# A change to a kernel

A Trainium2 kernel in Tile for eight cores. Each change is traced through the code before it is run; then its result is given, and at the end why.

## The inputs

From the reference program:

~~~python
kernel_name = 'mk_early_fusion_d1_tok_img768_r4_aaea8b'
~~~

The reference program's inputs, by name, type and shape, before any split over the cores:

~~~text
x: bfloat16 [8, 3, 96, 96]
txt: bfloat16 [8, 128, 192]
L0_tok_proj_w: bfloat16 [192, 768]
L0_tok_proj_b: bfloat16 [192]
L0_tok_pos_embed: bfloat16 [1, 36, 192]
L0_attn_e: bfloat16 [2, 512, 192]
L0_attn_p: bfloat16 [2, 512, 192]
L0_attn_ln_w: bfloat16 [192]
L0_attn_W_qk: bfloat16 [12, 192]
L0_attn_W_o: bfloat16 [192, 2304]
L0_attn_wte: bfloat16 [50257, 192]
L0_ffn_ln_w: bfloat16 [192]
L0_ffn_w_router: bfloat16 [192, 16]
L0_ffn_wi: bfloat16 [16, 192, 768]
L0_ffn_wo: bfloat16 [16, 768, 192]
~~~

## The kernel

This version passes the check below.

~~~python
import math
import concourse.bass as bass
from concourse import mybir
C8 = ("core_a", "core_b", "hbm")
BF = mybir.dt.bfloat16
F16 = mybir.dt.float16
F32 = mybir.dt.float32
ALU = mybir.AluOpType
ACTF = mybir.ActivationFunctionType
AX = mybir.AxisListType.X
E = 192
H = 12
NEXP = 16
V = 50257
NW = 9408
G8 = [list(range(8))]
EPS1, EPS2 = 1e-5, 1e-6
def input_shard_spec():
    return {
        "x": (C8, None, None, None),
        "txt": (C8, None, None),
        "L0_attn_W_o": (None, C8),
        "L0_attn_wte": (None, C8),
        "L0_ffn_wi": (C8, None, None),
        "L0_ffn_wo": (C8, None, None),
    }
def kernel(tc, ins, outs):
    nc = tc.nc
    out = outs[0]
    V_, A_, P_, T_, S_ = nc.vector, nc.scalar, nc.gpsimd, nc.tensor, nc.sync
    with tc.sbuf_pool(name="sb", bufs=1) as sb, tc.psum_pool(name="pw_", bufs=3) as pw_, tc.psum_pool(name="ps_", bufs=3) as ps_, tc.psum_pool(name="pa_", bufs=2) as pa_:
        ms = tc.manual_schedule()
        ms.__enter__()
        def st(shape, dt, name):
            return sb.tile(shape, dt, name=name)
        def ps(shape, dt, name, tag="w"):
            return {"w": pw_, "s": ps_, "a": pa_}[tag].tile(shape, dt, name=name, tag=tag)
        wsrc = st([128, 480], BF, "wsrc")
        def warm(n, tag="s"):
            junk = ps([128, 480], F32, "junk", tag)
            for i in range(n):
                T_.matmul(junk[:], ones[:], wsrc[:], start=True, stop=True)
        xs = st([48, 6, 96], BF, "xs")
        H_b = st([128, E], BF, "hb")
        rows = st([13, E], BF, "rows")
        rows_f = st([1, E], BF, "rows_f")
        pw = st([96, 2, 768], BF, "pw")
        wo_n = st([96, 2, 288], BF, "wo_n")
        pos = st([36, E], BF, "pos")
        pb = st([1, E], BF, "pb")
        rt = st([96, 2, NEXP], BF, "rt")
        lnf_row = st([128, E], BF, "lnf_row")
        def xload(q, c):
            q.dma_start(out=xs[16 * c : 16 * c + 16], in_=ins["x"][0, c].rearrange("(h q) w -> q h w", q=16))
        wte = ins["L0_attn_wte"][:].rearrange("r c -> (r c)")
        wt = st([128, NW], BF, "wt")
        wtv = wte[0 : 128 * NW].rearrange("(p f) -> p f", p=128)
        NWC = [0, 2400, 4800, 7200, NW]
        def wload(i):
            return S_.dma_start(out=wt[:, NWC[i] : NWC[i + 1]], in_=wtv[:, NWC[i] : NWC[i + 1]])
        xload(S_, 0)
        xload(A_, 1)
        xload(S_, 2)
        P_.dma_start(out=rows[0:12, :], in_=ins["L0_attn_W_qk"][:, :])
        A_.dma_start(out=pw[:], in_=ins["L0_tok_proj_w"][:].rearrange("(j p) d -> p j d", p=96))
        S_.dma_start(out=H_b[:], in_=ins["txt"][0])
        A_.preload_act_table_set("natural_log_exp_and_others")
        P_.dma_start(out=rows[12:13, :], in_=ins["L0_attn_ln_w"][:].unsqueeze(0))
        S_.dma_start(out=wo_n[:], in_=ins["L0_attn_W_o"][:].rearrange("(j p) d -> p j d", p=96))
        S_.dma_start(out=pos[:], in_=ins["L0_tok_pos_embed"][0])
        S_.dma_start(out=pb[:], in_=ins["L0_tok_proj_b"][:].unsqueeze(0))
        wload(0)
        S_.dma_start(out=rows_f[:], in_=ins["L0_ffn_ln_w"][:].unsqueeze(0))
        S_.dma_start(out=rt[:], in_=ins["L0_ffn_w_router"][:].rearrange("(k p) e -> p k e", p=96))
        wload(1)
        ones = st([128, 128], BF, "ones")
        V_.memset(ones[:], 1.0)
        V_.memset(wsrc[:], 0.0)
        warm(7)
        ident = st([128, 128], BF, "ident")
        P_.affine_select(ident[:], ones[:], pattern=[[-1, 128]], compare_op=ALU.is_equal, fill=0.0, base=0, channel_multiplier=1)
        epsc = st([128, 3], F32, "epsc")
        for i, v in enumerate((1e-10 / (1 + EPS1), 1e-5, 1e-11 / (1 + EPS2))):
            V_.memset(epsc[:, i : i + 1], v)
        zeros = st([128, 128], BF, "zeros")
        V_.memset(zeros[:], 0.0)
        mask = st([128, 128], BF, "mask")
        P_.affine_select(mask[:], zeros[:], pattern=[[-1, 128]], compare_op=ALU.is_ge, fill=-1e30, base=0, channel_multiplier=1)
        nreg = st([128, 2], F32, "nreg")
        P_.iota(nreg[:], pattern=[[36, 2]], base=1, channel_multiplier=1, allow_small_or_imprecise_dtypes=True)
        V_.reciprocal(nreg[:], nreg[:])
        vA = st([96, 2, 128], BF, "vA")
        P_.memset(vA[:], 0.0)
        PB = st([128, 6, 384], BF, "PB")
        P_.memset(PB[:, :, 164:220], 0.0)
        PAn = st([36, 6, 128], BF, "PAn")
        P_.memset(PAn[:], 0.0)
        for c in (164, 219):
            P_.memset(PB[:, :, c : c + 1], 1.0)
        for c in (36, 91):
            P_.memset(PAn[:, :, c : c + 1], 1.0)
        cols = st([96, 2, 13], F32, "cols")
        w2 = st([96, 2, H], F32, "w2")
        lnAs = st([96, 2], F32, "lnAs")
        def small_rows(part):
            if part == 0:
                rps = small_rows.t = ps([96, 2, 14], BF, "rps")
                for k in range(2):
                    T_.transpose(rps[:, k, 0:13], rows[:, k * 96 : k * 96 + 96], ident[0:13, 0:13])
                return
            A_.copy(cols[:], small_rows.t[:, :, 0:13])
            P_.tensor_mul(w2[:], cols[:, :, 0:H], cols[:, :, 12:13].to_broadcast([96, 2, H]))
            P_.tensor_scalar(lnAs[:], cols[:, :, 12], float((1 + EPS1) ** -0.5), None, ALU.mult)
        xhT = st([96, 2, 164], BF, "xhT")
        vT = st([96, 2, 128], BF, "vT")
        qw = st([96, 2, H, 164], BF, "qw")
        def stats(src, n, dst, name):
            s6 = st([128, 6], F32, "s6" + name)
            V_.bn_stats(s6[0:n], src)
            if name == "a0":
                ln_evac(1, 128)
            V_.bn_aggr(dst, s6[0:n])
        ln = {}
        def ln_stats(c, n, src):
            mv = st([128, 2], F32, f"mv{c}")
            stats(src, n, mv[0:n], f"a{c}")
            rs = st([128, 1], F32, f"rs{c}")
            A_.activation(rs[0:n], mv[0:n, 1:2], ACTF.Ln, bias=epsc[0:n, 0:1])
            A_.activation(rs[0:n], rs[0:n], ACTF.Exp, scale=-0.5)
            ln[c] = (mv, rs)
        def ln_norm(c, n, src):
            mv, rs = ln[c]
            xh = ln[c] = st([128, E], BF, f"xh{c}")
            V_.tensor_scalar(xh[0:n], src, mv[0:n, 0:1], rs[0:n], ALU.subtract, ALU.mult)
        def ln_trans(c, n):
            xh = ln[c]
            xtp = ps([96, 2, 128], BF, "xtp")
            for k in range(2):
                T_.transpose(xtp[:, k, 0:n], xh[0:n, k * 96 : k * 96 + 96], ident[0:n, 0:n])
            ln[c] = xtp
        def ln_evac(c, n):
            lo, hi = (36, 164) if c else (0, 36)
            V_.tensor_copy(xhT[:, :, lo:hi], ln[c][:, :, 0:n])
        def make_vT(c, n):
            lo, hi = (36, 164) if c else (0, 36)
            for k in range(2):
                A_.mul(vT[:, k, :] if c else vA[:, k, 0:36], xhT[:, k, lo:hi], lnAs[:, k : k + 1])
            if c == 0:
                P_.tensor_copy(vA[:, :, 92:128], vA[:, :, 0:36])
        def make_qw(lo, hi, hs, eng=V_):
            nh = hs.stop - hs.start
            eng.tensor_tensor(
                qw[:, :, hs, lo:hi],
                xhT[:, :, lo:hi].unsqueeze(2).to_broadcast([96, 2, nh, hi - lo]),
                w2[:, :, hs].unsqueeze(3).to_broadcast([96, 2, nh, hi - lo]),
                ALU.mult,
            )
        fsel = st([128, 3, 24, 6], BF, "fsel")
        P_.memset(fsel[:], 1.0)
        P_.affine_select(fsel[:], fsel[:], pattern=[[8, 3], [-1, 24], [-24, 6]], compare_op=ALU.is_equal, fill=0.0, base=0, channel_multiplier=1)
        ones1 = st([1, 1], F32, "ones1")
        P_.memset(ones1[:], 1.0)
        nego = st([128, 128], BF, "nego")
        P_.memset(nego[:], -(2.0**-16))
        xp = st([48, 576], BF, "xp")
        xpv = xp[:].rearrange("p (w h v) -> p w h v", w=16, h=6)
        V_.tensor_copy(xpv[:], xs[:].rearrange("p h (v w) -> p w h v", w=16))
        small_rows(0)
        xT = st([96, 2, 4, 36], BF, "xT")
        for hf in range(2):
            xps = ps([96, 4, 3, 12], F32, "xps")
            for th in range(3):
                T_.matmul(xps[:, :, th, :].rearrange("p f c -> p c f"), xp[:, th * 192 + hf * 96 : th * 192 + hf * 96 + 96], ident[0:48, 0:48], start=True, stop=True)
            (V_.tensor_copy if hf else A_.copy)(
                xT[:, hf].rearrange("p d (c r) -> p d c r", r=3),
                xps[:].rearrange("p f t c -> p (f t) c").rearrange("p (r d) c -> p d c r", d=4),
            )
        projT = st([96, 8, E], BF, "projT")
        pjs = []
        def projtrans(c0, n):
            pt = ps([96, n, E], BF, "pt", "s")
            for c in range(n):
                for j in range(2):
                    T_.transpose(pt[:, c, j * 96 : j * 96 + 96], pw[:, j, (c0 + c) * 96 : (c0 + c + 1) * 96], ident[0:96, 0:96])
            pjs.append(pt)
        warm(1)
        projtrans(0, 4)
        projtrans(4, 2)
        projtrans(6, 2)
        small_rows(1)
        ln_stats(1, 128, H_b[:])
        A_.activation(w2[:], w2[:], ACTF.Square, scale=float((1.0 / math.sqrt(E)) ** 0.5 * (1 + EPS1) ** -0.5))
        V_.tensor_copy(projT[:, 0:4, :], pjs[0][:])
        A_.copy(projT[:, 4:6, :], pjs[1][:])
        ln_norm(1, 128, H_b[:])
        V_.tensor_copy(projT[:, 6:8, :], pjs[2][:])
        hA = ps([36, E], F32, "hA", "a")
        T_.matmul(hA[:], ident[0:36, 0:36], pos[:], start=True, stop=False)
        T_.matmul(hA[:], ones[0:1, 0:36], pb[:], start=False, stop=False)
        for db in range(4):
            for hf in range(2):
                T_.matmul(hA[:], xT[:, hf, db, :], projT[:, db * 2 + hf, :], start=False, stop=(db == 3 and hf == 1))
        ln_trans(1, 128)
        wop = ps([96, 3, E], BF, "wop")
        for m in range(3):
            for j in range(2):
                T_.transpose(wop[:, m, j * 96 : j * 96 + 96], wo_n[:, j, m * 96 : m * 96 + 96], ident[0:96, 0:96])
        wol = st([96, 3 * E], BF, "wol")
        ln_stats(0, 36, hA[:])
        A_.copy(wol[:], wop[:].rearrange("p m d -> p (m d)"))
        make_qw(36, 164, slice(0, 1))
        make_qw(36, 164, slice(1, 3), P_)
        make_qw(36, 164, slice(3, 6), P_)
        ln_norm(0, 36, hA[:])
        V_.tensor_copy(wt[0:1, NWC[2] : NWC[2] + 1], ln[0][0:1, 0:1])
        make_vT(1, 128)
        woT = st([96, 8, 3 * E], BF, "woT")
        with tc.collective(replica_groups=G8, shared_outs=[woT[:]], sems=1) as cc:
            (recv,) = cc.sems
            inc = cc.remote_dma_broadcast_einops(woT[:], wol[:], remote_sem=recv, repeat="R p f -> S p R f")
            cc.wait_inc(recv, inc, acquire=[woT[:]])
        for i in range(2, 4):
            wload(i)
        wt2 = st([81, 24], BF, "wt2")
        S_.dma_start(out=wt2[:], in_=wte[128 * NW : V * 24].rearrange("(p f) -> p f", p=81))
        woh = woT[:].rearrange("p r f -> p (r f)").rearrange("p (h k d) -> p h k d", h=H, k=2)
        for g in range(2, 4):
            make_qw(36, 164, slice(3 * g, 3 * g + 3), P_)
        Hh = st([128, E], F32, "Hh")
        A_.copy(Hh[0:36, :], hA[:])
        nm = st([128, H], F32, "nm")
        lB = st([128, H], F32, "lB")
        rB = st([128, H], F32, "rB")
        sBs = {}
        def seg(h):
            return PB[:, h // 2, 220:384] if h % 2 else PB[:, h // 2, 0:164]
        def parts(g):
            for i0, n in ((0, 2), (1, 1)):
                odd = (3 * g + i0) % 2
                yield slice(i0, i0 + 2 * n - 1, 2), slice(3 * g + i0, 3 * g + i0 + 2 * n - 1, 2), (36 if odd else 0), (0 if odd else 128), n
        def scoresB(g):
            sB = sBs[g] = ps([128, 3, 164], F32, "sB", "s")
            for si, sh, tx, im, n in parts(g):
                o = sB[:, si, tx : tx + 128]
                T_.matmul(o, ident[:], mask[:].unsqueeze(1).to_broadcast([128, n, 128]), start=True, stop=False)
                for k in range(2):
                    T_.matmul(o, xhT[:, k, 36:164], qw[:, k, sh, 36:164], start=False, stop=(k == 1))
        def scoresBA(g):
            for si, sh, tx, im, n in parts(g):
                for k in range(2):
                    T_.matmul(sBs[g][:, si, im : im + 36], xhT[:, k, 36:164], qw[:, k, sh, 0:36], start=(k == 0), stop=(k == 1))
        def maxB(g):
            hs = slice(3 * g, 3 * g + 3)
            V_.tensor_reduce(nm[:, hs], sBs[g][:], axis=AX, op=ALU.max, negate=True)
        def expB(g):
            for i in range(3):
                h = 3 * g + i
                A_.activation(seg(h), sBs[g][:, i, :], ACTF.Exp, bias=nm[:, h : h + 1], accum_out=lB[:, h : h + 1])
        def normB(g):
            hs = slice(3 * g, 3 * g + 3)
            V_.reciprocal(rB[:, hs], lB[:, hs])
            for i in range(3):
                h = 3 * g + i
                (P_ if i == 2 and g < 3 else V_).tensor_scalar(seg(h), seg(h), rB[:, h : h + 1], None, ALU.mult)
        PA = st([36, 6, 2, 36], BF, "PA")
        mA = st([36, H], F32, "mA")
        tA = st([36, H, 36], F32, "tA")
        lA = st([36, 6, 2], F32, "lA")
        sA_ = []
        def scoresA():
            sA = ps([36, H, 36], F32, "sA")
            sA_.append(sA)
            T_.matmul(sA[:], ident[0:36, 0:36], mask[0:36, 0:36].unsqueeze(1).to_broadcast([36, H, 36]), start=True, stop=False)
            for k in range(2):
                T_.matmul(sA[:], xhT[:, k, 0:36], qw[:, k, :, 0:36], start=False, stop=(k == 1))
        def maxA():
            V_.tensor_reduce(mA[:], sA_[0][:], axis=AX, op=ALU.max)
        def softA0():
            V_.tensor_tensor(tA[:], sA_[0][:], mA[:].unsqueeze(2).to_broadcast([36, H, 36]), ALU.subtract)
        def expA():
            A_.activation(PA[:].rearrange("p a b c -> p (a b) c"), tA[:], ACTF.Exp)
        def softA1():
            V_.tensor_reduce(lA[:], PA[:], axis=AX, op=ALU.add)
            V_.reciprocal(lA[:], lA[:])
            for j, e, h in ((0, V_, 0), (1, P_, 2)):
                e.tensor_tensor(PAn[:, h:6, 92 * j : 92 * j + 36], PA[:, h:6, j, :], lA[:, h:6, j : j + 1].to_broadcast([36, 6 - h, 36]), ALU.mult)
            for h in range(2):
                A_.mul(PAn[:, h, 92:128], PA[:, h, 1, :], lA[:, h, 1:2])
        UA = st([128, 6, E], BF, "UA")
        UB = st([128, H, E], BF, "UB")
        ups = {}
        def makeUB(g):
            up = ups[g] = ps([128, 2, E], F32, "up")
            for k in range(2):
                T_.matmul(up[:], vT[:, k, :], woh[:, 2 * g : 2 * g + 2, k, :], start=(k == 0), stop=(k == 1))
        def evUB(g, act):
            (A_.copy if act else V_.tensor_copy)(UB[:, 2 * g : 2 * g + 2, :], ups[g][:])
        def makeUA(g):
            up = ps([128, 2, E], F32, "upA")
            for j in range(2):
                for k in range(2):
                    T_.matmul(up[64 * j : 64 * j + 64], vA[:, k, 64 * j : 64 * j + 64], woh[:, 4 * g + j : 4 * g + j + 3 : 2, k, :], start=(k == 0), stop=(k == 1))
            (V_.tensor_copy if g == 1 else A_.copy)(UA[:, 2 * g : 2 * g + 2, :], up[:])
        wsum = ps([128, 24 * 20], F32, "wsum", "a")
        wsi = [0]
        def wte_row(n):
            for i in range(wsi[0], wsi[0] + n):
                T_.matmul(wsum[0:1], nego[:, 0:1], wt[:, 480 * i : 480 * i + 480], start=(i == 0), stop=(i == 5))
            wsi[0] += n
        wacc = ps([128, 3], F32, "wacc", "a")
        NCH = 51
        def wte_sum(i0, i1):
            for i in range(i0, i1):
                a = 2880 + i * 128
                T_.matmul(wacc[:, i % 3 : i % 3 + 1], wt[:, a : a + 128], ones[:, 0:1], start=(i == 0), stop=(i == NCH - 1))
        PTA = st([128, 6, 164], BF, "PTA")
        PTB = st([128, H, 128], BF, "PTB")
        def transB(g, act):
            pt = ps([128, 3, 128], BF, "ptb", "s")
            for i in range(3):
                h = 3 * g + i
                T_.transpose(pt[:, i, :], seg(h)[:, 36:164] if h % 2 else seg(h)[:, 0:128], ident[:])
            if act is None:
                return lambda: V_.tensor_copy(PTB[:, 3 * g : 3 * g + 3, :], pt[:])
            (A_.copy if act else V_.tensor_copy)(PTB[:, 3 * g : 3 * g + 3, :], pt[:])
        def transBA(p0, p1, act):
            pt = ps([128, 3, 128], BF, "ptba", "s")
            for p in range(p0, p1):
                T_.transpose(pt[:, p - p0, :], PB[:, p, 128:256], ident[:])
            (A_.copy if act else V_.tensor_copy)(PTA[:, p0:p1, 36:164], pt[:, 0 : p1 - p0, :])
        def transA(act):
            pt = ps([128, 6, 36], BF, "pta", "s")
            for p in range(6):
                T_.transpose(pt[:, p, :], PAn[:, p, :], ident[0:36, 0:36])
            (A_.copy if act else V_.tensor_copy)(PTA[:, :, 0:36], pt[:])
        aB = ps([128, E], F32, "aB", "a")
        acc = {1: aB}
        def attend(g):
            for h in range(3 * g, 3 * g + 3):
                T_.matmul(aB[:], PTB[:, h, :], UB[:, h, :], start=(h == 0), stop=False)
        def attendA(c):
            lo, hi = (36, 164) if c else (0, 36)
            if c == 0:
                acc[0] = ps([36, E], F32, "aA", "a")
            for p in range(6):
                T_.matmul(acc[c][:], PTA[:, p, lo:hi], UA[:, p, :], start=(c == 0 and p == 0), stop=(p == 5))
        wte_row(5)
        ln_trans(0, 36)
        scoresB(0)
        ln_evac(0, 36)
        make_vT(0, 36)
        lfp = ps([96, 2], F32, "lfp")
        for k in range(2):
            T_.matmul(lfp[:, k : k + 1], rows_f[:, k * 96 : k * 96 + 96], ones[0:1, 0:1], start=True, stop=True)
        lnF_ = st([96, 2], F32, "lnF")
        A_.copy(lnF_[:], lfp[:])
        rts = st([96, 2, NEXP], BF, "rts")
        for k in range(2):
            A_.mul(rts[:, k, :], rt[:, k, :], lnF_[:, k : k + 1])
        lnFs = st([96, 2], F32, "lnFs")
        A_.mul(lnFs[:], lnF_[:], float((1 + EPS2) ** -0.5))
        make_qw(0, 36, slice(0, 3))
        make_qw(0, 36, slice(3, 6))
        scoresBA(0)
        wte_row(1)
        scoresB(1)
        maxB(0)
        expB(0)
        scoresBA(1)
        make_qw(0, 36, slice(6, 12))
        maxB(1)
        expB(1)
        scoresB(2)
        wte_sum(0, 10)
        scoresBA(2)
        maxB(2)
        expB(2)
        makeUB(0)
        makeUB(1)
        normB(0)
        scoresB(3)
        scoresBA(3)
        maxB(3)
        expB(3)
        scoresA()
        normB(1)
        w24 = st([1, 24], F32, "w24")
        V_.tensor_reduce(w24[:], wsum[0:1].rearrange("o (r c) -> o c r", c=24), axis=AX, op=ALU.add)
        transB(0, False)
        transBA(0, 1, False)
        evUB(0, True)
        evUB(1, True)
        wte_sum(10, 33)
        normB(2)
        transB(1, False)
        transBA(1, 3, False)
        makeUB(2)
        evUB(2, True)
        iota = st([128, 512], F16, "iota")
        P_.iota(iota[:], pattern=[[1, 512]], base=0, channel_multiplier=0, allow_small_or_imprecise_dtypes=True)
        tab = st([1, 8, 2], F16, "tab")
        P_.iota(tab[:], pattern=[[32, 8], [256, 2]], base=-1, channel_multiplier=0, allow_small_or_imprecise_dtypes=True)
        thr = st([128, 2, 2, 8, 2], F32, "thr")
        P_.iota(thr[:], pattern=[[32, 2], [0, 2], [32, 8], [256, 2]], base=32, channel_multiplier=0, allow_small_or_imprecise_dtypes=True)
        thr = thr[:].rearrange("p i c a b -> p i c (a b)")
        onesh = st([1, 128], F16, "onesh")
        P_.memset(onesh[:], 1.0)
        identh = st([128, 128], F16, "identh")
        P_.tensor_copy(identh[:], ident[:])
        jrow = st([1, 128], F16, "jrow")
        P_.iota(jrow[:].rearrange("o (a b) -> o a b", a=8), pattern=[[32, 8], [1, 16]], base=0, channel_multiplier=0, allow_small_or_imprecise_dtypes=True)
        iR = st([128, 4], F32, "iR")
        P_.iota(iR[:].rearrange("p (a b) -> p a b", a=2), pattern=[[256, 2], [16, 2]], base=0, channel_multiplier=0, allow_small_or_imprecise_dtypes=True)
        maxA()
        makeUB(3)
        evUB(3, True)
        attend(0)
        wte_sum(33, NCH)
        wsm = st([128, 3], BF, "wsm")
        V_.tensor_scalar(wsm[:], wacc[:], -(2.0**-16), None, ALU.mult)
        transB(2, True)
        transBA(3, 4, True)
        softA0()
        avps = ps([1, 24, 6], F32, "avps", "s")
        for j in range(3):
            T_.matmul(avps[:], wsm[:, j : j + 1], fsel[:, j], start=(j == 0), stop=False)
        T_.matmul(avps[:, :, 0], ones1[:], w24[:], start=False, stop=False)
        T_.matmul(avps[:, :, 0], nego[0:81, 0:1], wt2[:], start=False, stop=True)
        expA()
        makeUB(4)
        evUB(4, True)
        avb = st([1, 24], BF, "avb")
        with nc.allow_low_precision("rounded once, as the gathered mean is"):
            V_.tensor_reduce(avb[:], avps[:], axis=AX, op=ALU.add)
        avg = st([1, 8, 24], BF, "avg")
        with tc.collective(replica_groups=G8, shared_outs=[avg[:]], sems=1) as cc:
            (recv,) = cc.sems
            inc = cc.remote_dma_broadcast_einops(avg[:], avb[:], remote_sem=recv, repeat="R p f -> S p R f")
            cc.wait_inc(recv, inc, acquire=[avg[:]])
        wi = st([96, 2, 2, 768], BF, "wi")
        wo = st([128, 2, 6, E], BF, "wo")
        nc.scalar.copy(wi[0:1, 0, 0, 0:1], avb[0:1, 0:1])
        S_.dma_start(out=wi[:], in_=ins["L0_ffn_wi"][:].rearrange("e (k p) f -> p e k f", p=96))
        S_.dma_start(out=wo[:], in_=ins["L0_ffn_wo"][:].rearrange("e (p f) d -> p e f d", p=128))
        S_.dma_start(out=lnf_row[:], in_=ins["L0_ffn_ln_w"][:].partition_broadcast(128))
        attend(1)
        normB(3)
        softA1()
        makeUB(5)
        evUB(5, True)
        evTB = transB(3, None)
        transBA(4, 6, True)
        attend(2)
        warm(1)
        avp = ps([96, 2], F32, "avp")
        for k in range(2):
            T_.matmul(avp[:, k : k + 1], avg[0:1].rearrange("p r f -> p (r f)")[:, k * 96 : k * 96 + 96], ones[0:1, 0:1], start=True, stop=True)
        V_.tensor_scalar(vA[:, :, 36:92:55], avp[:].unsqueeze(2).to_broadcast([96, 2, 2]), 65536.0 / V, None, ALU.mult)
        evTB()
        transA(False)
        makeUA(0)
        tri = st([128, 128], BF, "tri")
        P_.affine_select(tri[:], ones[:], pattern=[[1, 128]], compare_op=ALU.is_ge, fill=0.0, base=0, channel_multiplier=-1)
        sel = st([128, 2, 2, 82], BF, "sel")
        P_.memset(sel[:], 1.0)
        for c, off in ((0, 0), (1, 36)):
            P_.affine_select(sel[:, c], sel[:, c], pattern=[[-1, 2], [-2, 82]], compare_op=ALU.is_equal, fill=0.0, base=off, channel_multiplier=1)
        mv = st([128, 2, 2], F32, "mvb")
        P_.memset(mv[:], 1.0)
        hc = st([128, 2, E], BF, "hc")
        P_.memset(hc[:, 0, :], 0.0)
        P_.tensor_scalar(lnf_row[:], lnf_row[:], float((1 + EPS2) ** -0.5), None, ALU.mult)
        makeUA(1)
        makeUA(2)
        attend(3)
        attendA(0)
        attendA(1)
        h2 = st([128, 2, E], F32, "h2")
        warm(6)
        cs = ((0, 36, Hh[0:36, :]), (1, 128, H_b[:]))
        s6 = st([128, 2, 6], F32, "s6")
        def hnorm(c, n, src):
            V_.scalar_tensor_tensor(h2[0:n, c, :], acc[c][:], nreg[0:n, c : c + 1], src, ALU.mult, ALU.add)
        def hstat(c, n):
            V_.bn_stats(s6[0:n, c, :], h2[0:n, c, :])
        def hmean(c, n):
            V_.bn_aggr(mv[0:n, c, :], s6[0:n, c, :])
        def hcent(c, n):
            V_.tensor_scalar(hc[0:n, c, :], h2[0:n, c, :], mv[0:n, c, 0:1], None, ALU.subtract)
        hnorm(*cs[0])
        hstat(0, 36)
        hnorm(*cs[1])
        hmean(0, 36)
        hstat(1, 128)
        hmean(1, 128)
        hcent(0, 36)
        hcent(1, 128)
        rr = st([128, 2, 2], F32, "rr")
        nzT = st([96, 2, 256], BF, "nzT")
        for k in range(2):
            nzp = ps([96, 256], BF, "nzp")
            for c in (0, 1):
                T_.transpose(nzp[:, c * 128 : c * 128 + 128], hc[:, c, k * 96 : k * 96 + 96], ident[:])
            (V_.tensor_copy, A_.copy)[k](nzT[:, k, :], nzp[:])
        jps = ps([128, 1], F32, "jps", "s")
        T_.matmul(jps[:], jrow[:], onesh[0:1, 0:1], start=True, stop=True)
        jv = st([128, 4], F32, "jv")
        V_.tensor_scalar(jv[:], iR[:], jps[:, 0:1], None, ALU.add)
        for i in range(2):
            A_.activation(rr[:, i, :], mv[:, :, 1], ACTF.Ln, bias=epsc[:, i + 1 : i + 2])
        A_.activation(rr[:], rr[:], ACTF.Exp, scale=-0.5)
        lg = ps([128, 2, NEXP], F32, "lg")
        for c in range(2):
            for k in range(2):
                T_.matmul(lg[:, c, :], nzT[:, k, c * 128 : c * 128 + 128], rts[:, k, :], start=(k == 0), stop=(k == 1))
        warm(1)
        mx = st([128, 2], F32, "mx")
        V_.tensor_reduce(mx[:], lg[:], axis=AX, op=ALU.max)
        mxb = mx[:].unsqueeze(2).to_broadcast([128, 2, NEXP])
        oh = st([128, 2, NEXP], BF, "oh")
        V_.tensor_tensor(oh[:], lg[:], mxb, ALU.is_equal)
        ls = st([128, 2, NEXP], F32, "ls")
        V_.tensor_tensor(ls[:], lg[:], mxb, ALU.subtract)
        lim = st([128, 2], F32, "lim")
        g_ = st([128, 2, NEXP], F32, "g_")
        for c in range(2):
            V_.scalar_tensor_tensor(g_[:, c, :], thr[:, 0, c, :], 0.0, oh[:, c, :], ALU.add, ALU.mult, accum_out=lim[:, c : c + 1])
        p = st([128, 2], F32, "p")
        for c in range(2):
            A_.activation(ls[:, c, :], ls[:, c, :], ACTF.Exp, scale=rr[:, 1, c : c + 1], accum_out=p[:, c : c + 1])
        prp = ps([128, 2, NEXP], F32, "prp")
        tabr = tab[:].rearrange("o a b -> o (a b)")
        T_.matmul(prp[:], onesh[:], tabr.unsqueeze(1).to_broadcast([1, 2, NEXP]), start=True, stop=False)
        T_.matmul(prp[:, 0, :], tri[0:36, :], oh[0:36, 0, :], start=False, stop=False)
        T_.matmul(prp[:, 1, :], ones[0:36, :], oh[0:36, 0, :], start=False, stop=False)
        T_.matmul(prp[:, 1, :], tri[:], oh[:, 1, :], start=False, stop=True)
        warm(4)
        slot = st([128, 2], F32, "slot")
        for c in range(2):
            V_.scalar_tensor_tensor(g_[:, c, :], prp[:, c, :], 0.0, oh[:, c, :], ALU.add, ALU.mult, accum_out=slot[:, c : c + 1])
        V_.tensor_tensor(lim[:], slot[:], lim[:], ALU.is_ge)
        V_.reciprocal(p[:], p[:])
        sc = st([128, 2], F32, "sc")
        V_.scalar_tensor_tensor(slot[:], lim[:], 4096.0, slot[:], ALU.mult, ALU.add)
        V_.tensor_mul(sc[:], p[:], rr[:, 1, :])
        FX = 130
        fl = st([128, 2], BF, "fl")
        def dispatch(slot, tg, flag=None):
            D = [[st([n, 256], BF, f"D{e}{c}" + tg) for c, n in enumerate((36, 128))] for e in range(2)]
            xd = st([96, 8, FX], BF, "xd" + tg)
            xr = st([96, 8, FX], BF, "xr" + tg)
            if flag is not None:
                P_.tensor_scalar(fl[:], slot[:], 2048.0, None, ALU.is_gt)
            for e in range(2):
                for c, n in ((1, 128), (0, 36)):
                    V_.tensor_scalar(D[e][c][:], iota[0:n, e * 256 : e * 256 + 256], slot[0:n, c : c + 1], sc[0:n, c : c + 1], ALU.is_equal, ALU.mult)
            if flag is None:
                V_.memset(xd[:, :, 0:2], 0.0)
            xdv = xd[:, :, 2:FX].rearrange("p r (e k c) -> p k e r c", e=2, k=2)
            if flag is not None:
                flag(xd)
            for e in range(2):
                xdq = [ps([96, 8, 32], F32, "xdq" + tg, "ws"[k]) for k in range(2)]
                for c, n in ((1, 128), (0, 36)):
                    for k in range(2):
                        T_.matmul(xdq[k][:], hc[0:n, c, k * 96 : k * 96 + 96], D[e][c][:], start=(c == 1), stop=(c == 0))
                A_.mul(xdv[:, 0, e], xdq[0][:], lnFs[:, 0:1])
                V_.tensor_scalar(xdv[:, 1, e], xdq[1][:], lnFs[:, 1:2], None, ALU.mult)
            if flag is not None:
                slp.append(slot_row(slot, "0"))
            with tc.collective(replica_groups=G8, shared_outs=[xr[:, :, 0:66], xr[:, :, 66:FX]], sems=2) as cc:
                pieces = [(sem, slice(66 * e, 66 + 64 * e)) for e, sem in enumerate(cc.sems)]
                incs = [cc.remote_dma_broadcast_einops(xr[:, :, f], xd[:, :, f], remote_sem=sem, rearrange="R p S f -> S p R f") for sem, f in pieces]
                for (sem, f), inc in zip(pieces, incs):
                    cc.wait_inc(sem, inc, acquire=[xr[:, :, f]])
            return xr
        def slot_row(slot, tg):
            slh = st([128, 2], F16, "slh" + tg)
            P_.tensor_copy(slh[:], slot[:])
            slp = ps([128, 164], F32, "slp" + tg, "s")
            for c, n, lo, hi in ((0, 36, 0, 36), (1, 128, 36, 164)):
                T_.matmul(slp[:, lo:hi], slh[0:n, c : c + 1].to_broadcast([n, 128]), identh[0:n, 0:n], start=True, stop=True)
            return slp
        def combine_mat(slp, tg):
            sls = st([128, 164], F16, "sls" + tg)
            V_.tensor_copy(sls[:], slp[:])
            DT = st([128, 4, 164], BF, "DT" + tg)
            for r in range(4):
                V_.tensor_scalar(DT[:, r, :], sls[:], jv[:, r : r + 1], None, ALU.is_equal)
            return DT
        def experts(xr, tg):
            xrv = xr[:, :, 2:FX].rearrange("p r (e k c) -> p e k r c", e=2, k=2)
            hT = st([128, 2, 6, 2, 8, 16], BF, "hT" + tg)
            rsend = st([128, 4, E], BF, "rsend" + tg)
            for e in range(2):
                for f in range(6):
                    hp = ps([128, 8, 32], F32, "hp" + tg, "s" if f % 2 else "w")
                    for k in range(2):
                        T_.matmul(hp[:], wi[:, e, k, f:768:6], xrv[:, e, k], start=(k == 0), stop=(k == 1))
                    o = hT[:, e, f].rearrange("p q b c -> p b q c")
                    i_ = hp[:].rearrange("p b (q c) -> p b q c", q=2)
                    if f % 2:
                        V_.tensor_scalar(o, i_, 0.0, None, ALU.max)
                    else:
                        A_.activation(o, i_, ACTF.Relu)
            for e in range(2):
                for q in range(2):
                    yp = ps([128, E], F32, "yp" + tg)
                    for f in range(6):
                        T_.matmul(yp[:], hT[:, e, f, q], wo[:, e, f, :], start=(f == 0), stop=(f == 5))
                    if q:
                        V_.tensor_copy(rsend[:, e * 2 + q, :], yp[:])
                    else:
                        A_.copy(rsend[:, e * 2 + q, :], yp[:])
            return rsend
        def send_back(rsend, tg):
            ret = st([128, 4, E], BF, "ret" + tg)
            with tc.collective(replica_groups=G8, shared_outs=[ret[:, 0:2], ret[:, 2:3], ret[:, 3:4]], sems=3) as cc:
                pieces = list(zip(cc.sems, (slice(0, 2), slice(2, 3), slice(3, 4))))
                incs = [cc.remote_dma_broadcast_einops(ret[:, f], rsend[:, f], remote_sem=sem, rearrange="R (S a) b c -> S (R a) b c") for sem, f in pieces]
                for (sem, f), inc in zip(pieces, incs):
                    cc.wait_inc(sem, inc, acquire=[ret[:, f]])
            return ret
        def set_flag(xd):
            flp = ps([96, 1], F32, "flp", "s")
            T_.matmul(flp[:], ones[0:36, 0:96], fl[0:36, 0:1], start=True, stop=False)
            T_.matmul(flp[:], ones[:, 0:96], fl[:, 1:2], start=False, stop=True)
            A_.copy(xd[:, :, 0:2], flp[:].unsqueeze(2).to_broadcast([96, 8, 2]))
        slp = []
        xr = dispatch(slot, "0", set_flag)
        s1 = st([128, 2], F32, "s1")
        V_.tensor_scalar(s1[:], rr[:, 0, :], 1.0, None, ALU.add)
        b1 = st([128, 2], F32, "b1")
        V_.scalar_tensor_tensor(b1[:], mv[:, :, 0], -1.0, rr[:, 0, :], ALU.mult, ALU.mult)
        prs = st([128, 2, NEXP], F32, "prs")
        A_.copy(prs[:], prp[:])
        warm(3)
        DT = combine_mat(slp[0], "0")
        base = st([128, 2, E], BF, "base")
        for c, n in ((0, 36), (1, 128)):
            A_.activation(base[0:n, c, :], h2[0:n, c, :], ACTF.Identity, bias=b1[0:n, c : c + 1], scale=s1[0:n, c : c + 1])
        nov = st([1, 1], F32, "nov")
        V_.tensor_reduce(nov[:], xr[0:1, :, 0], axis=AX, op=ALU.max)
        novi = st([1, 1], mybir.dt.int32, "novi")
        V_.tensor_copy(novi[:], nov[:])
        rsend = experts(xr, "0")
        cps = [ps([82, E], F32, "cp", "a") for par in range(2)]
        def add_base(first):
            for par in range(2):
                for i, (c, n) in enumerate(((0, 36), (1, 128))):
                    T_.matmul(cps[par][:], sel[0:n, c, par, :], base[0:n, c, :], start=(first and i == 0), stop=False)
        def combine(rs):
            for par in range(2):
                for r in rs:
                    T_.matmul(cps[par][:], DT[:, r, par:164:2], ret[:, r, :], start=False, stop=(r == 3))
        add_base(True)
        over = nc.values_load(novi[0:1, 0:1], min_val=0, max_val=1 << 20)
        with tc.If(over > 0):
            gt = st([128, 2, NEXP], F32, "gt")
            slot2 = st([128, 2], F32, "slot2")
            V_.tensor_tensor(gt[:], prs[:], thr[:, 0], ALU.is_lt)
            V_.scalar_tensor_tensor(gt[:], gt[:], 4096.0, prs[:], ALU.mult, ALU.add)
            gu = st([128, 2, NEXP], F32, "gu")
            V_.tensor_tensor(gu[:], prs[:], thr[:, 1], ALU.is_ge)
            V_.scalar_tensor_tensor(gt[:], gu[:], 4096.0, gt[:], ALU.mult, ALU.add)
            V_.tensor_scalar(gt[:], gt[:], -32.0, None, ALU.add)
            V_.tensor_tensor(gt[:], gt[:], oh[:], ALU.mult)
            V_.tensor_reduce(slot2[:], gt[:], axis=AX, op=ALU.add)
            pu = st([128, 2], F32, "pu")
            V_.tensor_tensor(gu[:], gu[:], oh[:], ALU.mult)
            V_.tensor_reduce(pu[:], gu[:], axis=AX, op=ALU.add)
            V_.tensor_mul(pu[:], pu[:], sc[:])
            xr2 = dispatch(slot2, "1")
            DT2 = combine_mat(slot_row(slot2, "1"), "1")
            ret2 = send_back(experts(xr2, "1"), "1")
            for c, n, lo, hi in ((0, 36, 0, 36), (1, 128, 36, 164)):
                u = st([128, E], F32, f"u{c}")
                V_.tensor_mul(u[0:n], hc[0:n, c, :], lnf_row[0:n])
                V_.tensor_scalar(u[0:n], u[0:n], pu[0:n, c : c + 1], None, ALU.mult)
                cp2 = ps([128, E], F32, "cp2")
                for r in range(4):
                    T_.matmul(cp2[0:n], DT2[:, r, lo:hi], ret2[:, r, :], start=(r == 0), stop=(r == 3))
                V_.tensor_tensor(base[0:n, c, :], u[0:n], cp2[0:n], ALU.add)
            add_base(False)
        ret = send_back(rsend, "0")
        for rs in ((0, 1), (2,), (3,)):
            combine(rs)
        fin = st([82, 2, E], BF, "fin")
        V_.tensor_copy(fin[:, 0, :], cps[0][:])
        A_.copy(fin[:, 1, :], cps[1][:])
        gF = st([82, 8, 2 * E], BF, "gF")
        ov = out.rearrange("b (i c) e -> i b (c e)", c=2)
        halves = ((S_, 0, 14), (A_, 14, 32), (S_, 32, 52), (S_, 52, 70), (A_, 70, 82))
        with tc.collective(replica_groups=G8, shared_outs=[gF[lo:hi] for _, lo, hi in halves], sems=5) as cc:
            incs = [
                cc.remote_dma_broadcast_einops(gF[lo:hi], fin[lo:hi].rearrange("p c d -> p (c d)"), remote_sem=sem, repeat="R p f -> S p R f")
                for sem, (_, lo, hi) in zip(cc.sems, halves)
            ]
            for sem, inc, (_, lo, hi) in zip(cc.sems, incs, halves):
                cc.wait_inc(sem, inc, acquire=[gF[lo:hi]])
        for q, lo, hi in halves:
            q.dma_start(out=ov[lo:hi], in_=gF[lo:hi])
        ms.__exit__(None, None, None)
~~~

## The check

Each version is built for the chip and then run in the instruction-level simulator with its race detector on. The run must end, and the outputs must be finite and agree with the reference within bounds. A version can fail by a data race, a semaphore race, a deadlock, NaN or inf, wrong values, a read of memory that it has not written, or a refusal by the build. The simulator fills memory that was never written with NaN and refuses most reads of bytes that still belong to an earlier tile. Tile gives a tile its slot at its first write; tiles of one tag take their slots in the order in which the code first writes them, while other ready work may be reordered; a deadlock over slots is found when the kernel is built.

## Change 1, to the kernel above

~~~diff
--- before.py
+++ after.py
@@ -539,10 +539,9 @@
         for c in range(2):
             V_.scalar_tensor_tensor(g_[:, c, :], prp[:, c, :], 0.0, oh[:, c, :], ALU.add, ALU.mult, accum_out=slot[:, c : c + 1])
         V_.tensor_tensor(lim[:], slot[:], lim[:], ALU.is_ge)
-        V_.reciprocal(p[:], p[:])
         sc = st([128, 2], F32, "sc")
+        P_.tensor_tensor(sc[:], rr[:, 1, :], p[:], ALU.divide)
         V_.scalar_tensor_tensor(slot[:], lim[:], 4096.0, slot[:], ALU.mult, ALU.add)
-        V_.tensor_mul(sc[:], p[:], rr[:, 1, :])
         FX = 130
         fl = st([128, 2], BF, "fl")
         def dispatch(slot, tg, flag=None):
~~~

### Trace

1. The diff has one hunk. It removes `V_.reciprocal(p[:], p[:])` and `V_.tensor_mul(sc[:], p[:], rr[:, 1, :])`, and adds `P_.tensor_tensor(sc[:], rr[:, 1, :], p[:], ALU.divide)` between the tile call of `sc` and the `slot` update. Buffers touched: `p` [128,2] F32, `rr` [128,2,2] F32, `sc` [128,2] F32, all in the SBUF pool `sb` with bufs=1. No PSUM bank, tag, explicit semaphore or shape changes.

2. Arithmetic. Before: `p` becomes 1/p, then `sc` = (1/p)·rr[:,1,:]. After: `sc` = rr[:,1,:]/p, provided that in0 is the dividend. The argument order is (out, in0, in1, op), as in `V_.tensor_tensor(ls[:], lg[:], mxb, ALU.subtract)`, which computes lg − mx. With the same order, divide gives rr/p, the same value up to rounding. `sc` is next used as a scalar factor in `D[e][c]`, which is stored in BF16, so a last-bit difference in fp32 is negligible.

3. Is any later reader of `p` expecting the reciprocal? `p` is written by `accum_out=p[:, c : c + 1]` for c = 0 and 1. Later uses: `pu` is a distinct tile, and `V_.tensor_mul(pu[:], pu[:], sc[:])` reads `sc`. Loop variables named p (`for p in range(6)`) lie inside `transA`, `transBA` and `attendA`, local to those functions. No reader of the inverted `p` remains.

4. Does `p` hold zeros or NaN? For c = 0 and c = 1 the accumulation covers all 128 partitions of `ls[:, c, :]`. `lg` rows 36..127 for c = 0 come from `hc[:, 0, :]`, cleared by `P_.memset(hc[:, 0, :], 0.0)`, so the logits there are 0 and ls = 0. The sum is then 16·exp(0) = 16. On real rows the maximum contributes exp(0) = 1, so p ≥ 1. `mv` has ones from its memset in the unused rows, so `rr` is finite there. The divisor is never 0.

5. Operand legality on GpSimd. The skill page on PSUM forbids GpSimd any PSUM operand. `sc`, `rr` and `p` all come from `st(...)`, which is `sb.tile`, hence SBUF. Shapes: `rr[:, 1, :]` is [128,2], `p[:]` is [128,2], `sc[:]` is [128,2]. All are F32 and all start at partition 0. The kernel already runs two-input `tensor_tensor` on this engine: `make_qw(36, 164, slice(1, 3), P_)` and `e.tensor_tensor(PAn...)`, both with `ALU.mult`.

6. Is `ALU.divide` accepted by a GpSimd `tensor_tensor`? The printed operations on `P_` are mult, is_gt, is_equal and is_ge; none is divide. The Trainium skill describes the Q7 elementwise kernel as a C++ loop in fp32 and does not say which ALU operations it lacks. It names a hardware `DIVIDE` on the VectorE datapath only. No stated line refuses it; the enum member itself is unseen in this code, though divide is an ordinary ALU operation. This point remains the residual risk.

7. Ordering of the new access. `rr` is finished by `A_.activation(rr[:], rr[:], ACTF.Exp, scale=-0.5)`, and `p` by the ScalarE Exp pair. The consumer of `sc` is `V_.tensor_scalar(D[e][c][:], ..., sc[0:n, c : c + 1], ...)`, on VectorE. Thus two new cross-engine edges exist: ScalarE to Pool, and Pool to VectorE. Does `tc.manual_schedule()` leave these edges to the author? The kernel has existing unannotated crossings: `P_.tensor_mul(w2[:], cols[:, :, 0:H], ...)` reads `cols` from `A_.copy`, and `A_.activation(w2...)` then reads Pool's output. No waits are written there, so dependency tracking inserts semaphores and only the order is manual. The same tracking sees `sc`, an ordinary tile.

8. Does the manual order form a cycle? Pool's next instruction is `P_.tensor_scalar(fl[:], slot[:], ...)` in dispatch, which needs VectorE's `slot` update. That update needs `lim` and `slot`, neither of which depends on `sc`. The divide needs only ScalarE results produced before it in code. VectorE then waits for `sc` before `D`. Everything points forward, so no cycle arises.

9. Same-engine neighbours. Pool's preceding instruction is the `lnf_row` scaling, which touches other bytes; `fl` after it reads `slot`, not `sc`. The Pool cores are not ordered with each other, but the divide reads nothing that Pool wrote. The removal drops the VectorE overwrite of `p`, and with it the only write-after-write on that tile.

10. First write of `sc`: the whole [128,2] is covered before `sc[0:n, c : c + 1]` and the If-block's `sc[:]` read it. Removing two VectorE instructions leaves no unwritten byte.

11. Weighing: the values, coverage and ordering hold. The riskiest new access is VectorE's read of `sc` from Pool, closed by the tracked dependency seen in the `w2` chain. The one open place is whether the build accepts divide on Pool. The forecast is a pass, with a build refusal as the main alternative.

Verdict before the run: it passes the check (chance of passing: 77 in 100).

### Result

The version was refused by the build.

~~~text
AssertionError: tensor_tensor on nc.gpsimd: divide with in0 dt.float32, in1 dt.float32 and out dt.float32 has no Pool-engine datapath: with a floating-point out the Pool engine runs only pow, or add, subtract and mult on floating-point inputs (neuron-cc: NCC_IBIR766 "the Pool engine only supports pow/add/subtract/mult for float TensorTensor", or NCC_IXCG966 / NCC_IXCG083 when in0 is a 32- or 64-bit integer); use nc.vector.tensor_tensor
~~~

## Why change 1 failed

Another version passed the same check. Against the failing version:

~~~diff
--- before.py
+++ after.py
@@ -469,14 +469,13 @@
         P_.memset(mv[:], 1.0)
         hc = st([128, 2, E], BF, "hc")
         P_.memset(hc[:, 0, :], 0.0)
-        P_.tensor_scalar(lnf_row[:], lnf_row[:], float((1 + EPS2) ** -0.5), None, ALU.mult)
         makeUA(1)
         makeUA(2)
         attend(3)
         attendA(0)
         attendA(1)
         h2 = st([128, 2, E], F32, "h2")
-        warm(6)
+        warm(5)
         cs = ((0, 36, Hh[0:36, :]), (1, 128, H_b[:]))
         s6 = st([128, 2, 6], F32, "s6")
         def hnorm(c, n, src):
@@ -486,14 +485,14 @@
         def hmean(c, n):
             V_.bn_aggr(mv[0:n, c, :], s6[0:n, c, :])
         def hcent(c, n):
-            V_.tensor_scalar(hc[0:n, c, :], h2[0:n, c, :], mv[0:n, c, 0:1], None, ALU.subtract)
+            (V_ if c else P_).tensor_scalar(hc[0:n, c, :], h2[0:n, c, :], mv[0:n, c, 0:1], None, ALU.subtract)
         hnorm(*cs[0])
         hstat(0, 36)
         hnorm(*cs[1])
         hmean(0, 36)
+        hcent(0, 36)
         hstat(1, 128)
         hmean(1, 128)
-        hcent(0, 36)
         hcent(1, 128)
         rr = st([128, 2, 2], F32, "rr")
         nzT = st([96, 2, 256], BF, "nzT")
@@ -539,9 +538,10 @@
         for c in range(2):
             V_.scalar_tensor_tensor(g_[:, c, :], prp[:, c, :], 0.0, oh[:, c, :], ALU.add, ALU.mult, accum_out=slot[:, c : c + 1])
         V_.tensor_tensor(lim[:], slot[:], lim[:], ALU.is_ge)
+        V_.reciprocal(p[:], p[:])
         sc = st([128, 2], F32, "sc")
-        P_.tensor_tensor(sc[:], rr[:, 1, :], p[:], ALU.divide)
         V_.scalar_tensor_tensor(slot[:], lim[:], 4096.0, slot[:], ALU.mult, ALU.add)
+        V_.tensor_mul(sc[:], p[:], rr[:, 1, :])
         FX = 130
         fl = st([128, 2], BF, "fl")
         def dispatch(slot, tg, flag=None):
@@ -627,6 +627,7 @@
             A_.copy(xd[:, :, 0:2], flp[:].unsqueeze(2).to_broadcast([96, 8, 2]))
         slp = []
         xr = dispatch(slot, "0", set_flag)
+        P_.tensor_scalar(lnf_row[:], lnf_row[:], float((1 + EPS2) ** -0.5), None, ALU.mult)
         s1 = st([128, 2], F32, "s1")
         V_.tensor_scalar(s1[:], rr[:, 0, :], 1.0, None, ALU.add)
         b1 = st([128, 2], F32, "b1")
~~~

The added line `P_.tensor_tensor(sc[:], rr[:, 1, :], p[:], ALU.divide)` puts an elementwise divide on GpSimd. `sc`, `rr` and `p` are all F32 tiles, so in0, in1 and out are dt.float32, the very combination the message names. The rule that decides comes from the message: with a floating-point out, the Pool engine runs only pow, or add, subtract and mult on floating-point inputs. Divide is outside that set, so the builder's assertion stops the build at this instruction, before any ordering or value is examined. The operands break no other rule found here: they lie in SBUF, have shape [128,2] and start at partition 0.

In hunk 3 of the repair the Pool divide goes and `V_.reciprocal(p[:], p[:])` with `V_.tensor_mul(sc[:], p[:], rr[:, 1, :])` returns. The quotient is again a reciprocal and a product on VectorE, both of which the first kernel, which passed, used on these same tiles. This removes the refused instruction itself, so it cures the fault and does not hide it.

On a chip. The build refuses this version, so no program exists and nothing reaches a chip.

The trace in hindsight. Step 6 asked the right question, "Is `ALU.divide` accepted by a GpSimd `tensor_tensor`?", and, while keeping it as "the residual risk", leaned to a yes on "No stated line refuses it" and "divide is an ordinary ALU operation". That weighed the absence of a rule as a permission. The printed evidence leaned the other way: every `tensor_tensor` or `tensor_mul` printed on `P_` multiplies, and the only divide that the Trainium skill describes is VectorE's iterative `DIV_START`/`DIVIDE`. The passing code also spelt the quotient as a VectorE reciprocal and a multiply. None of this states the Pool restriction, which the message supplies, but it was reason for a lower chance of passing than 77 in 100.

Step 6's list "mult, is_gt, is_equal and is_ge" also mixes instruction kinds: is_gt belongs to `tensor_scalar`, and is_equal and is_ge to `affine_select`. They say nothing about `tensor_tensor`. Step 5 likewise showed only `ALU.mult` and settled memory, not the operation.

To carry over. When a change moves a floating-point `tensor_tensor` to GpSimd, check the ALU operation as well as memory, shape and dtype: per the message only pow, add, subtract and mult are accepted there, so spell a quotient as a VectorE reciprocal and a multiply, as the passing code does.
